# A change to a kernel

A Trainium2 kernel in raw Bass. Each change is traced through the code before it is run; then its result is given, and at the end why.

## The inputs

The reference program's inputs, by name, type and shape:

~~~text
L0_attn_hidden_states: float32 [8, 512, 128]
L0_attn_Wq: float32 [128, 128]
L0_attn_bq: float32 [128]
L0_attn_Wk: float32 [128, 128]
L0_attn_bk: float32 [128]
L0_attn_Wv: float32 [128, 128]
L0_attn_bv: float32 [128]
L0_attn_Wo: float32 [384, 128]
L0_attn_bo: float32 [128]
L0_attn_Wg: float32 [128, 3]
L0_attn_bg: float32 [3]
L0_attn_Wc: float32 [512, 128]
L0_attn_bc: float32 [128]
L0_attn_Ws: float32 [128, 1]
L0_attn_bs: float32 [1]
L0_ffn_Wq: float32 [1024, 128]
L0_ffn_keys: float32 [8, 32, 2, 64]
L0_ffn_W_down: float32 [8192, 128]
L0_ffn_W_up: float32 [8192, 128]
~~~

## The kernel

This version passes the check below. Parts that the changes do not touch are left out, as marked.

~~~python
from contextlib import ExitStack
import concourse.bass as bass
from concourse import mybir
from concourse.alu_op_type import AluOpType as ALU
F32 = mybir.dt.float32
BF16 = mybir.dt.bfloat16
ACT = mybir.ActivationFunctionType
AX_X = mybir.AxisListType.X
P = 128
RATIO = 4
SELECT_K = 64
WINDOW = 32
# ... lines 13 to 15 left out
HEADS = 8
# ... lines 17 to 21 left out
PAIRS = [(5, 0), (6, 0), (7, 0), (0, 7), (0, 6), (0, 5), (0, 4), (0, 3), (0, 2), (0, 1), (2, 0),
# ... lines 23 to 26 left out
CANDS = len(PAIRS)
THIRDS = CANDS - 1 - 2 * SLOTS
TWO = 2 * CANDS
# ... lines 30 to 49 left out
OUT_SCALE = 256 * 1e5
# ... lines 51 to 54 left out
def program(nc, x, wq, bq, wk, bk, wv, bv, wo, bo, wg, bg, wc, bc, ws, bs,
            ffn_wq, ffn_keys, ffn_down, ffn_up, out):
    B, L, D = x.shape
    assert D == P and L % P == 0 and B % 2 == 0
    TB = L // P
    TILES = B * TB
    BLOCKS = L // RATIO
    WPT = P // WINDOW
# ... lines 63 to 68 stand in the diff
    ctx = ExitStack()
    with ctx:
        def sb(name, shape, dt=F32):
            return ctx.enter_context(nc.sbuf_tensor(name, shape, dt))
        def bank(name):
            return ctx.enter_context(nc.psum_tensor(name, [P, 512], F32))
        def sem(name):
            return ctx.enter_context(nc.semaphore(name))
        sim_bank = [bank(f"sim{i}") for i in range(2)]
        scratch = [bank(f"scratch{i}") for i in range(2)]
        s_bank = bank("s_bank")
        out_bank = s_bank
        c_bank = bank("c_bank")
        f_bank = bank("f_bank")
# ... lines 83 to 88 stand in the diff
        neg_half = sb("neg_half", [P, TILES])
        win_mask = sb("win_mask", [P, TB, WKEYS], BF16)
        ident16 = sb("ident16", [P, P], BF16)
        wq_sb, wk_sb, wv_sb = (sb(n, [P, D]) for n in ("wq_sb", "wk_sb", "wv_sb"))
        wc_sb = sb("wc_sb", [P, RATIO, D])
        wo_sb = sb("wo_sb", [P, 3, D])
        bq_sb, bqs_sb, bk_sb, bv_sb, bc_sb = (sb(n, [P, 1]) for n in ("bq_sb", "bqs_sb", "bk_sb", "bv_sb", "bc_sb"))
# ... lines 96 to 108 left out
        order = sb("order", [P, HEADS, CANDS], BF16)
        zw_sb = sb("zw_sb", [P, 4])
        zw_rows = sb("zw_rows", [P, B, 4, B])
        up_sb = sb("up_sb", [TWO, D])
        x_sb = sb("x_sb", [P, TILES, D])
# ... lines 114 to 118 left out
        geluT = sb("geluT", [TWO, TILES * P])
# ... lines 120 to 139 left out
        qcs, kcs, vcs = (sb(n, [P, CS]) for n in ("qcs", "kcs", "vcs"))
# ... lines 141 to 148 left out
        pT_win = sb("pT_win", [WKEYS + 1, TB, P])
        pT_cs = sb("pT_cs", [P, 2, P])
        spare = sb("spare", [P, 2, TB, D])
        sum2, nmean2, sq2, var2, rstd2, nmr2 = (
            sb(n, [P, TB]) for n in ("sum2", "nmean2", "sq2", "var2", "rstd2", "nmr2"))
        s_norm = [sb(f"s_norm{i}", [P, TB, D]) for i in range(2)]
# ... lines 155 to 157 left out
        gap = [sb(f"gap{i}", [P, HEADS, CANDS]) for i in range(4)]
        slot_gap = sb("slot_gap", [P, HEADS, SLOTS])
        last8 = [sb(f"last8_{i}", [P, HEADS, 8]) for i in range(2)]
        past = sb("past", [P, HEADS, CANDS])
        side = sb("side", [P, HEADS, CANDS], BF16)
        key = [sb(f"key{i}", [P, HEADS, CANDS], BF16) for i in range(2)]
        slot_key = sb("slot_key", [P, HEADS, SLOTS], BF16)
        key8 = sb("key8", [P, HEADS, 8], BF16)
        over = sb("over", [P, HEADS, CANDS], BF16)
        out_by = sb("out_by", [P, HEADS, CANDS])
        drop = sb("drop", [P, HEADS, CANDS])
        den = [sb(f"den{i}", [P, HEADS]) for i in range(2)]
# ... lines 170 to 175 stand in the diff
        tanh1_f = sb("tanh1_f", [P, TB, D])
        half_f = sb("half_f", [P, TB, D])
        y1 = sb("y1", [P, TB, D])
        y3 = sb("y3", [P, TB, D])
        y_sb = sb("y_sb", [P, TB, D])
        x_in = [sem(f"x_in{i}") for i in range(4)]
        keys_in, fwq_in, zw_in, down_in, w_late = (
            sem(n) for n in ("keys_in", "fwq_in", "zw_in", "down_in", "w_late"))
        FWQ_DMAS, ZW_DMAS, DOWN_DMAS, LATE_DMAS = 2, 2 + 4, 2, 9 + TB + 1
        bqs_done = sem("bqs_done")
        consts = sem("consts")
        keysT_ready, keysT_out, fold_ready, sim_w_done, expert_of_done, experts_ready, experts_in = (
            sem(n) for n in ("keysT_ready", "keysT_out", "fold_ready", "sim_w_done", "expert_of_done", "experts_ready",
                             "experts_in"))
        gaps_step, gaps_of_done = sem("gaps_step"), sem("gaps_of_done")
        stats1, mean1, norm1_ready, xn_done = (
            sem("stats1"), sem("mean1"), sem("norm1_ready"), [sem("xn_done_even"), sem("xn_done_odd")])
        pool_step = sem("pool_step")
        xt_full, xt_out, side_full, side_out = (sem(n) for n in ("xt_full", "xt_out", "side_full", "side_out"))
        zw_done, z_ready, z_done, gate_ready = (sem(n) for n in ("zw_done", "z_ready", "z_done", "gate_ready"))
        unit_full, unit_out = sem("unit_full"), sem("unit_out")
        sim_ready, sim_top8, sim_used, top_done = sem("sim_ready"), sem("sim_top8"), sem("sim_used"), sem("top_done")
        topT_ready, topT_out, gap_ready, gap_out = (sem(n) for n in ("topT_ready", "topT_out", "gap_ready", "gap_out"))
        slot_gap_done, last8_done, past_done, side_done = (
            sem(n) for n in ("slot_gap_done", "last8_done", "past_done", "side_done"))
        key_done, slot_key_done, key8_done, over_done = (
            sem(n) for n in ("key_done", "slot_key_done", "key8_done", "over_done"))
# ... lines 203 to 208 stand in the diff
        away_done = sem("away_done")
        gate_exp, gate_step, gate_sig, gate_inv = (sem(n) for n in ("gate_exp", "gate_step", "gate_sig", "gate_inv"))
        s_ready, max_done, p_exp, rinv_done, rgate_done, p_scaled = (
            sem(n) for n in ("s_ready", "max_done", "p_exp", "rinv_done", "rgate_done", "p_scaled"))
        out_ready, sums2, mean2, squares2, norm2_step, norm2_ready, s_done = (
            sem(n) for n in ("out_ready", "sums2", "mean2", "squares2", "norm2_step", "norm2_ready", "s_done"))
        y_step, y_free, y_done, y_stored = sem("y_step"), sem("y_free"), sem("y_done"), sem("y_stored")
# ... lines 216 to 220 left out
        M_UNITS = 12
        (U_QW, U_KW, U_VW, U_COMP, U_SEL, U_SELT, U_QK, U_V,
         U_VWW, U_VWC, U_PTW, U_PTC) = range(M_UNITS)
        def m_unit(b, k):
            return M_UNITS * b + k
# ... lines 226 to 232 stand in the diff
        @block.sync
        def _(sp):
            for i, (b0, b1) in enumerate(X_PARTS):
                sp.dma_start(x_sb[:, TB * b0:TB * b1, :], x_v[:, TB * b0:TB * b1, :]).then_inc(x_in[i], 16)
            sp.dma_start(zw_sb[:, 0:1], ws[:, :]).then_inc(zw_in, 16)
            sp.dma_start(zw_sb[:, 1:4], wg[:, :]).then_inc(zw_in, 16)
            for k, src in enumerate([bs[0:1], bg[0:1], bg[1:2], bg[2:3]]):
                sp.dma_start(bz_sb[k * B:(k + 1) * B, :],
                             src.rearrange("(a n) -> a n", a=1).to_broadcast([B, 1])).then_inc(zw_in, 16)
            for dst, src in ((down_sb, ffn_down), (wup_sb, ffn_up)):
                sp.dma_start(dst[:, :, :], src[0:2 * P, :].rearrange("(k p) d -> p k d", p=P)).then_inc(down_in, 16)
            for dst, src in ((wq_sb, wq), (wk_sb, wk), (wv_sb, wv)):
                sp.dma_start(dst[:, :], src[:, :]).then_inc(w_late, 16)
            for dst, src in ((bq_sb, bq), (bk_sb, bk), (bv_sb, bv), (bc_sb, bc)):
                sp.dma_start(dst[:, :], src.rearrange("(n a) -> n a", a=1)).then_inc(w_late, 16)
            sp.dma_start(wc_sb[:, :, :], wc.rearrange("(r p) n -> p r n", p=P)).then_inc(w_late, 16)
            sp.dma_start(wo_sb[:, :, :], wo.rearrange("(r p) n -> p r n", p=P)).then_inc(w_late, 16)
            for j in range(TB):
                sp.dma_start(vww[WKEYS:WKEYS + 1, j, :], bo.rearrange("(a n) -> a n", a=1)).then_inc(w_late, 16)
            sp.wait_ge(consts, CONSTS)
            sp.dma_start(pT_win[WKEYS:WKEYS + 1, :, :], ones_row[:, :].rearrange("a (t p) -> a t p", t=TB)
                         ).then_inc(w_late, 16)
            def store_y(b):
# ... lines 256 to 266 stand in the diff
            def step(ins):
                steps[0] += 1
                ins.then_inc(consts, 1)
                pool.wait_ge(consts, steps[0])
            nc.gpsimd.memset(zw_rows[:, :, :, :], 0.0)
# ... lines 272 to 310 left out
            def past_of(n):
                pool.wait_ge(last8_done, n + 1)
                if n >= 1:
                    pool.wait_ge(side_done, n)
                nc.gpsimd.tensor_tensor(past[:, :, :], gap[n % 4][:, :, :],
                                        last8[n % 2][:, :, 7:8].to_broadcast([P, HEADS, CANDS]),
                                        ALU.subtract).then_inc(past_done, 1)
            def keys_of(n):
                pool.wait_ge(side_done, n + 1)
# ... lines 320 to 322 left out
                nc.gpsimd.tensor_tensor(key[n % 2][:, :, :], side[:, :, :], order[:, :, :],
                                        ALU.add).then_inc(key_done, 1)
            def over_of(n):
                pool.wait_ge(key8_done, n + 1)
                if n >= 1:
                    pool.wait_ge(out_by_done, n)
                nc.gpsimd.tensor_tensor(over[:, :, :], key[n % 2][:, :, :],
                                        key8[:, :, 7:8].to_broadcast([P, HEADS, CANDS]),
# ... lines 331 to 337 stand in the diff
            def weigh(n):
                pool.wait_ge(rden_done, n + 1)
                if n >= 2:
                    pool.wait_ge(c_ready, n - 1)
                nc.gpsimd.tensor_tensor(wgt[n % 2][:, :, :], prob[n % 2][:, :, :],
                                        rden[n % 2][:, :].unsqueeze(2).to_broadcast([P, HEADS, CANDS]),
                                        ALU.mult).then_inc(wgt_done, 1)
            def gelu_times_weights(b):
                pool.wait_ge(c_out, b + 1)
                if b >= 1:
                    pool.wait_ge(f_ready, b)
                nc.gpsimd.tensor_tensor(actT[:, :], geluT[:, bass.ts(b, L)], c_sb[:, :],
                                        ALU.mult).then_inc(act_done, 1)
# ... lines 351 to 366 left out
            def scale_probs(b):
# ... lines 368 to 388 left out
            def gate_silu(b):
                pool.wait_ge(f_out, b + 1)
                if b >= 1:
                    pool.wait_ge(y_step, 2 * b)
                nc.gpsimd.tensor_tensor(y1[:, :, :], tanh1_f[:, :, :], half_f[:, :, :], ALU.mult).then_inc(y_step, 1)
            def gate_attention(b):
                pool.wait_ge(y_step, 2 * b + 1)
                pool.wait_ge(s_done, b + 1)
                if b >= 1:
                    pool.wait_ge(y_done, b)
                nc.gpsimd.tensor_tensor(y3[:, :, :], y1[:, :, :], s_norm[b % 2][:, :, :],
                                        ALU.mult).then_inc(y_step, 1)
            def add_input(b):
                pool.wait_ge(y_step, 2 * b + 2)
                pool.wait_ge(y_free, b + 1)
                nc.gpsimd.tensor_tensor(y_sb[:, :, :], y3[:, :, :], x_sb[:, bass.ts(b, TB), :],
                                        ALU.add).then_inc(y_done, 1)
            def turn(n):
# ... lines 407 to 427 left out
                if j == 3 and b - 2 in rows:
                    add_input(b - 2)
                if n == 2:
                    sum_gates()
# ... lines 432 to 439 stand in the diff
            for half in range(2):
                act.dma_start(fwq_sb[half * DKEY:(half + 1) * DKEY, :, :],
                              ffn_wq[bass.ts(half, HEADS * DKEY), :].rearrange("(h c) d -> c h d", h=HEADS)
                              ).then_inc(fwq_in, 16)
            def norm_rows(b):
                act.wait_ge(norm1_ready, 1 + [b0 <= b < b1 for b0, b1 in NORM_GROUPS].index(True))
                for t in range(TB * b, TB * b + TB):
                    last = nc.scalar.activation(xn_all[:, t, :], x_sb[:, t, :], ACT.Identity,
                                                bias=nmr1[:, t:t + 1], scale=rstd1[:, t:t + 1])
# ... lines 449 to 467 left out
            def take_topT(n):
                act.wait_ge(topT_ready, n + 1)
                nc.scalar.activation(topT[:, :], t_bank[:, 0:2 * P], ACT.Copy).then_inc(topT_out, 1)
            def take_gaps(n):
                act.wait_ge(gap_ready, n + 1)
                if n >= 4:
                    act.wait_ge(drop_done, n - 3)
                nc.scalar.activation(gap[n % 4][:, :, :].rearrange("p h c -> p (h c)"), t_bank[:, 0:HEADS * CANDS],
                                     ACT.Copy).then_inc(gap_out, 1)
# ... lines 477 to 483 left out
            nc.scalar.activation(up_sb[:, :], c_bank[0:TWO, 2 * P:3 * P], ACT.Copy).then_inc(experts_in, 1)
# ... lines 485 to 490 left out
            nc.scalar.activation(bqs_sb[:, :], bq_sb[:, :], ACT.Copy, scale=SCALE).then_inc(bqs_done, 1)
            act.wait_ge(bqs_done, 1)
            act.wait_ge(gate_ready, 1)
            nc.scalar.activation(gexp[:, :, :, :],
# ... lines 495 to 503 stand in the diff
                if n >= 1:
                    act.wait_ge(drop_done, n)
                nc.scalar.activation(out_by[:, :, :], over[:, :, :], ACT.Relu, scale=OUT_SCALE).then_inc(out_by_done, 1)
            def exps(n):
                d = n % 2
                act.wait_ge(drop_done, n + 1)
                if n >= 2:
                    act.wait_ge(wgt_done, n - 1)
                    act.wait_ge(rden_done, n - 1)
# ... lines 513 to 516 left out
            def unit(b, k, outs):
                act.wait_ge(unit_full, m_unit(b, k) + 1)
                for dst, cols, bias, scale in outs:
                    src = scratch[k % 2][0:dst.shape[0], cols:cols + dst.shape[1]]
                    if bias is None:
                        last = nc.scalar.activation(dst, src, ACT.Copy)
                    else:
                        last = nc.scalar.activation(dst, src, ACT.Identity, bias=bias[:, 0:1], scale=scale)
                last.then_inc(unit_out, 1)
# ... lines 526 to 531 left out
            def row_squares(b):
# ... lines 533 to 535 left out
                for j in range(TB):
                    last = nc.scalar.activation(spare[:, 1, j, :], out_bank[:, bass.ts(j, D)], ACT.Square,
                                                bias=nmean2[:, j:j + 1], accum_out=sq2[:, j:j + 1])
                last.then_inc(squares2, 1)
            def norm_attention(b):
# ... lines 541 to 543 left out
                for j in range(TB):
                    last = nc.scalar.activation(s_norm[b % 2][:, j, :], out_bank[:, bass.ts(j, D)], ACT.Identity,
                                                bias=nmr2[:, j:j + 1], scale=rstd2[:, j:j + 1])
                last.then_inc(s_done, 1)
            def weights_out(b):
                act.wait_ge(c_ready, TB * b + TB)
                if b >= 1:
                    act.wait_ge(act_done, b)
                nc.scalar.activation(c_sb[:, :], c_bank[0:TWO, :], ACT.Copy).then_inc(c_out, 1)
            def silu_parts(b):
                act.wait_ge(f_ready, b + 1)
                if b >= 1:
                    act.wait_ge(y_step, 2 * b - 1)
                f_v = f_bank[:, :].rearrange("p (t d) -> p t d", t=TB)
                nc.scalar.activation(tanh_f[:, :, :], f_v, ACT.Tanh, scale=0.5).then_inc(tanh_done, 1)
                nc.scalar.activation(half_f[:, :, :], f_v, ACT.Copy, scale=0.5)
                act.wait_ge(tanh_done, b + 1)
                nc.scalar.activation(tanh1_f[:, :, :], tanh_f[:, :, :], ACT.Identity, bias=1.0).then_inc(f_out, 1)
            def take_queries(b):
                act.wait_ge(unit_full, m_unit(b, U_QW) + 1)
                overlap = bass.AP(scratch[U_QW % 2], 0, [[512, P], [STEP_W, L // WINDOW], [1, WINDOW]])
                nc.scalar.activation(qw[:, :].rearrange("p (w t) -> p w t", t=WINDOW), overlap, ACT.Identity,
                                     bias=bqs_sb[:, 0:1], scale=SCALE).then_inc(unit_out, 1)
# ... lines 567 to 585 stand in the diff
                act.wait_ge(rankT_ready, 1)
                nc.scalar.activation(rankT[:, :, :], f_bank[:, 0:TILES].rearrange("p (t b) -> p t b", b=B),
                                     ACT.Copy, scale=-1.0).then_inc(rankT_out, 1)
            def pick_matrix(b):
                if b == 0:
# ... lines 591 to 598 left out
                nc.scalar.activation(pick[:, :, :], away[:, :, :], ACT.Relu, bias=1.0, scale=-1.0).then_inc(pick_done, 1)
            def turn(n):
                b, j = divmod(n, TB)
                now, past_row = b in rows, b - 1 in rows
                if j == 3 and now:
                    unit(b, U_COMP, [(csT[:, 0:BLOCKS], 0, bc_sb, 1.0)])
                if n - 2 in tiles:
                    side_of(n - 2)
# ... lines 607 to 626 stand in the diff
                    unit(b, U_KW, [(kw[:, :], 0, bk_sb, 1.0)])
                if n >= 2 and n - 1 in tiles:
                    take_gaps(n - 1)
                if j == 0 and past_row:
                    unit(b - 1, U_V, [(vcs[:, :], 0, bv_sb, 1.0)])
# ... lines 632 to 642 left out
                if j == 3 and now:
                    unit(b, U_QK, [(qcs[:, :], 0, bqs_sb, SCALE), (kcs[:, :], CS, bk_sb, 1.0)])
                if n - 3 in tiles:
                    exps(n - 3)
                if n == 1:
# ... lines 648 to 655 stand in the diff
                for j in range(TB):
                    last = nc.vector.bn_stats(st[:, j, :], src(j))
                last.then_inc(counter, 1)
                dve.wait_ge(counter, before + 1)
                for j in range(TB):
# ... lines 661 to 700 left out
            def invert_sums(n):
                d = n % 2
                dve.wait_ge(den_done, n + 1)
                if n >= 2:
                    dve.wait_ge(wgt_done, n - 1)
                nc.vector.reciprocal(rden[d][:, :], den[d][:, :]).then_inc(rden_done, 1)
# ... lines 707 to 732 left out
            def gaps_of_pairs(n):
                dve.wait_ge(gap_out, n + 1)
                if n >= 1:
                    dve.wait_ge(last8_done, n)
                first = t_bank[:, 0:HEADS * CANDS].rearrange("p (h c) -> p h c", c=CANDS)[:, :, 0:SLOTS]
                nc.vector.tensor_tensor(slot_gap[:, :, :], first, gap[n % 4][:, :, SLOTS:2 * SLOTS],
                                        ALU.min).then_inc(slot_gap_done, 1)
            def gaps_of_thirds(n):
                dve.wait_ge(slot_gap_done, 2 * n + 1)
                nc.vector.tensor_tensor(slot_gap[:, :, 0:THIRDS], slot_gap[:, :, 0:THIRDS],
                                        gap[n % 4][:, :, 2 * SLOTS:CANDS - 1], ALU.min).then_inc(slot_gap_done, 1)
            def last_gaps(n):
                dve.wait_ge(slot_gap_done, 2 * n + 2)
                if n >= 2:
                    dve.wait_ge(past_done, n - 1)
                for h in range(HEADS):
# ... lines 749 to 755 stand in the diff
                nc.vector.tensor_tensor(slot_key[:, :, :], k[:, :, 0:SLOTS], k[:, :, SLOTS:2 * SLOTS],
                                        ALU.min).then_inc(slot_key_done, 1)
            def keys_of_thirds(n):
                dve.wait_ge(slot_key_done, 2 * n + 1)
                nc.vector.tensor_tensor(slot_key[:, :, 0:THIRDS], slot_key[:, :, 0:THIRDS],
                                        key[n % 2][:, :, 2 * SLOTS:CANDS - 1], ALU.min).then_inc(slot_key_done, 1)
            def last_keys(n):
                dve.wait_ge(slot_key_done, 2 * n + 2)
                if n >= 1:
                    dve.wait_ge(over_done, n)
                for h in range(HEADS):
                    last = nc.vector.max(key8[:, h, :], slot_key[:, h, :])
                last.then_inc(key8_done, 1)
# ... lines 769 to 771 left out
            def select_tokens(n):
# ... lines 773 to 778 left out
                src, dst = z_sb[0:B, :], sel_a
                for r in range(SELECT_K // 8):
# ... lines 781 to 790 left out
                    src, dst = dst, (sel_b if dst is sel_a else sel_a)
# ... lines 792 to 802 left out
            def inverse_row_sums(b):
                dve.wait_ge(p_exp, b + 1)
                nc.vector.reciprocal(rinv[:, :], rsum[:, :]).then_inc(rinv_done, 1)
            def maxima(b):
                dve.wait_ge(s_ready, b + 1)
                nc.vector.tensor_reduce(nmax[:, 0:TB], s_bank[:, 0:TB * WKEYS].rearrange("p (g k) -> p g k", g=TB),
                                        AX_X, ALU.max, negate=True)
                nc.vector.tensor_reduce(nmax[:, TB:TB + 1], s_bank[:, TB * WKEYS:TB * WKEYS + BLOCKS], AX_X, ALU.max,
                                        negate=True)
                nc.vector.tensor_reduce(nmax[0:SELECT_K, TB + 1:TB + 2],
                                        s_bank[0:SELECT_K, TB * WKEYS + BLOCKS:TB * WKEYS + CS], AX_X, ALU.max,
                                        negate=True).then_inc(max_done, 1)
            def turn(n):
# ... lines 816 to 846 left out
                if n == 1:
                    select_tokens(2)
                    gaps_of_pairs(0)
                    gaps_of_thirds(0)
                    last_gaps(0)
                if n == 2:
# ... lines 853 to 860 stand in the diff
            def fold_weights():
                pe.wait_ge(keys_in, 16)
                for t in range(2):
                    last = nc.tensor.transpose(f_bank[:, bass.ts(t, P)], keys_sb[:, t, :], ident[:, :])
# ... lines 865 to 893 left out
            def scores(n):
                pe.wait_ge(xt_out, n // TB + 1)
                if n >= 2:
                    pe.wait_ge(sim_used, 2 * n - 2)
                mm(sim_bank[n % 2][:, :], xT_all[:, bass.ts(n, P)], sim_w[:, :],
                   start=True, stop=True).then_inc(sim_ready, 1)
            def top_columns(n):
                pe.wait_ge(top_done, 2 * n + 2)
                if n >= 1:
                    pe.wait_ge(slot_gap_done, 2 * n - 1)
                for k in range(2):
                    last = nc.tensor.transpose(
                        t_bank[:, bass.ts(k, P)],
                        top[n % 2][:, bass.ts(k, HALF_V), :].rearrange("p v r -> p (v r)"), ident[:, :])
                last.then_inc(topT_ready, 1)
            def pair_gaps(n):
                pe.wait_ge(topT_out, n + 1)
                for k in range(2):
                    last = mm(t_bank[:, bass.ts(k, HALF_H * CANDS)], topT[:, bass.ts(k, P)],
# ... lines 913 to 931 stand in the diff
                mm(o[:, 0:WTOK], w[:, :], xT_all[:, bass.ds(b * L, WTOK)],
                   start=True, stop=True).then_inc(unit_full, 1)
            def project_blocks(b):
                o = fill(m_unit(b, U_COMP), U_COMP % 2)
                rows = xT_all[:, bass.ts(b, L)].rearrange("p (c r) -> p r c", r=RATIO)
# ... lines 937 to 954 left out
            def project_values(b):
                o = fill(m_unit(b, U_V), U_V % 2)
                mm(o[:, 0:CS], wv_sb[:, :], csT[:, :], start=True, stop=True).then_inc(unit_full, 1)
            def attention_scores(b):
# ... lines 959 to 973 left out
            def values_out(b):
                o = fill(m_unit(b, U_VWW), U_VWW % 2)
                for g in range(TB):
                    k0 = g * WPT * STEP_W
                    last = mm(o[0:WKEYS, bass.ts(g, D)], vw[:, k0:k0 + WKEYS], wo_sb[:, WIN, :], start=True, stop=True)
                last.then_inc(unit_full, 1)
            def block_values_out(b):
                o = fill(m_unit(b, U_VWC), U_VWC % 2)
                mm(o[:, 0:D], vcs[:, 0:BLOCKS], wo_sb[:, COMP, :], start=True, stop=True)
                mm(o[0:SELECT_K, D:2 * D], vcs[:, BLOCKS:CS], wo_sb[:, SEL, :], start=True, stop=True).then_inc(unit_full, 1)
            def transpose_probs(b):
                pe.wait_ge(p_scaled, b + 1)
                o = fill(m_unit(b, U_PTW), U_PTW % 2)
                for g in range(TB):
                    last = nc.tensor.transpose(o[0:WKEYS, bass.ts(g, P)], p_win[:, g, :], ident[:, :])
                last.then_inc(unit_full, 1)
                o = fill(m_unit(b, U_PTC), U_PTC % 2)
                nc.tensor.transpose(o[:, 0:P], p_cs[:, 0:BLOCKS], ident[:, :])
                nc.tensor.transpose(o[0:SELECT_K, P:P + SELECT_K], p_cs[0:SELECT_K, BLOCKS:CS],
                                    ident[0:SELECT_K, 0:SELECT_K]).then_inc(unit_full, 1)
            def attention_out(b):
# ... lines 995 to 1003 left out
                last.then_inc(out_ready, 1)
            def turn(n):
                b, j = divmod(n, TB)
                now, past_row = b in rows, b - 1 in rows
                if n >= 2 and n - 1 in tiles:
                    top_columns(n - 1)
                if j == 0 and past_row:
                    attention_scores(b - 1)
                    project_values(b - 1)
                    values_out(b - 1)
# ... lines 1014 to 1020 stand in the diff
                    project_window(b, U_KW, wk_sb)
                if j == 3 and now:
                    transpose_selected(b)
                if n >= 2 and n - 1 in tiles:
                    pair_gaps(n - 1)
# ... lines 1026 to 1075 left out
            for b in range(B):
                if b == 1:
                    pe.wait_ge(z_done, 1)
                    for t in range(TB):
                        last = nc.tensor.transpose(z_bank[:, bass.ts(t, 4 * B)], z_sb[:, bass.ts(t, P)],
                                                   ident[0:4 * B, 0:4 * B])
                    last.then_inc(gate_ready, 1)
# ... lines 1083 to 1090 stand in the diff
def kernel(**inputs):
    import numpy as np
    import concourse.bacc as bacc
    from concourse.bass_utils import run_bass_kernel_spmd
# ... lines 1095 to 1105 left out
~~~

## The check

Each version is built for the chip and then run in the instruction-level simulator with its race detector on. The run must end, and the outputs must be finite and agree with the reference within bounds. A version can fail by a data race, a semaphore race, a deadlock, NaN or inf, wrong values, a read of memory that it has not written, or a refusal by the build. The simulator fills memory that was never written with NaN and refuses most reads of bytes that still belong to an earlier tile.

## Change 1, to the kernel above

~~~diff
--- before.py
+++ after.py
@@ -63,6 +63,7 @@
     WKEYS = STEP_W * (WPT - 1) + WINDOW
     WTOK = STEP_W * WPT * (TB - 1) + WKEYS
     CS = BLOCKS + SELECT_K
+    LAST = 2
     SCALE = float((D // N_HEADS) ** -0.5)
     HK = HEADS * KEYS
     assert TB == 4 and BLOCKS == P and TB * WKEYS + CS <= 512 and 2 * HK <= 512
@@ -83,6 +84,7 @@
         t_bank = bank("t_bank")
         side_bank = [c_bank, f_bank]
         z_bank = s_bank
+        last_c, last_f = sim_bank
         ident = sb("ident", [P, P])
         ones_row = sb("ones_row", [1, TB * P])
         rank_row = sb("rank_row", [P, SELECT_K])
@@ -170,6 +172,10 @@
         rden = [sb(f"rden{i}", [P, HEADS]) for i in range(2)]
         prob = [sb(f"prob{i}", [P, HEADS, CANDS]) for i in range(2)]
         wgt = [sb(f"wgt{i}", [P, HEADS, CANDS]) for i in range(2)]
+        last_drop = sb("last_drop", [P, HEADS, CANDS])
+        last_y = sb("last_y", [P, TB, D])
+        st2 = sb("st2", [P, TB, 6])
+        mv2 = sb("mv2", [P, TB, 2])
         c_sb = sb("c_sb", [TWO, L])
         actT = sb("actT", [TWO, L])
         tanh_f = sb("tanh_f", [P, TB, D])
@@ -203,6 +209,10 @@
         out_by_done, drop_done, den_done, rden_done = (
             sem(n) for n in ("out_by_done", "drop_done", "den_done", "rden_done"))
         wgt_done, c_ready, c_out = (sem(n) for n in ("wgt_done", "c_ready", "c_out"))
+        last_past, last_key, last_kept, last_prob, last_den, last_wgt = (
+            sem(n) for n in ("last_past", "last_key", "last_kept", "last_prob", "last_den", "last_wgt"))
+        late_act, last_act, last_moments, last_norm, last_step, last_done = (
+            sem(n) for n in ("late_act", "last_act", "last_moments", "last_norm", "last_step", "last_done"))
         act_done, f_ready, tanh_done, f_out = sem("act_done"), sem("f_ready"), sem("tanh_done"), sem("f_out")
         sel_step, rank_out, rankT_ready, rankT_out, pick_done = (
             sem(n) for n in ("sel_step", "rank_out", "rankT_ready", "rankT_out", "pick_done"))
@@ -226,7 +236,6 @@
         x_v = x.rearrange("b (t p) d -> p (b t) d", p=P)
         out_v = out.rearrange("b (t p) d -> p (b t) d", p=P)
         CONSTS = 5 + WPT
-        TURNS = TILES + 2 * TB
         tiles = range(TILES)
         rows = range(B)
         block = ctx.enter_context(nc.Block())
@@ -256,11 +265,16 @@
                 sp.wait_ge(y_done, b + 1)
                 sp.dma_start(out_v[:, bass.ts(b, TB), :], y_sb[:, :, :]).then_inc(y_stored, 16)
             sp.sem_inc(y_free, 1)
-            for b in range(B):
+            for b in range(B - 1):
                 store_y(b)
                 sp.wait_ge(y_stored, 16 * (b + 1))
-                if b < B - 1:
+                if b < B - 2:
                     sp.sem_inc(y_free, 1)
+            for k in range(TB // LAST):
+                sp.wait_ge(last_done, k + 1)
+                sp.dma_start(out_v[:, bass.ds(TILES - TB + LAST * k, LAST), :], last_y[:, bass.ts(k, LAST), :]
+                             ).then_inc(y_stored, 16)
+            sp.wait_ge(y_stored, 16 * (B - 1 + TB // LAST))
         @block.gpsimd
         def _(pool):
             steps = [0]
@@ -331,7 +345,9 @@
                                         ALU.subtract).then_inc(over_done, 1)
             def drop_of(n):
                 pool.wait_ge(out_by_done, n + 1)
-                if n >= 1:
+                if n == TILES - 2:
+                    pool.wait_ge(last_prob, 1)
+                elif n >= 1:
                     pool.wait_ge(den_done, n)
                 nc.gpsimd.tensor_tensor(drop[:, :, :], gap[n % 4][:, :, :], out_by[:, :, :],
                                         ALU.add).then_inc(drop_done, 1)
@@ -432,8 +448,25 @@
                 if n == 3:
                     normalise_gates()
             rank_tokens()
-            for n in range(TURNS):
+            for n in range(TILES):
                 turn(n)
+            past_of(TILES - 2)
+            over_of(TILES - 3)
+            weigh(TILES - 4)
+            drop_of(TILES - 3)
+            over_of(TILES - 2)
+            scale_probs(B - 1)
+            weigh(TILES - 3)
+            drop_of(TILES - 2)
+            gate_silu(B - 2)
+            weigh(TILES - 2)
+            gate_attention(B - 2)
+            add_input(B - 2)
+            pool.wait_ge(last_moments, 2)
+            pool.wait_ge(s_done, B - 1)
+            nc.gpsimd.tensor_scalar(var2[:, :], mv2[:, :, 1], 1.0, 4e-6, ALU.mult, ALU.add).then_inc(last_moments, 1)
+            pool.wait_ge(last_moments, 3)
+            nc.gpsimd.tensor_tensor(rstd2[:, :], var2[:, :], neg_half[:, 0:TB], ALU.pow).then_inc(last_moments, 1)
         @block.scalar
         def _(act):
             act.dma_start(keys_sb[:, :, :], ffn_keys.rearrange("(t h) k s c -> (h k) t (s c)", t=2)).then_inc(keys_in, 16)
@@ -495,9 +528,13 @@
                                  z_bank[:, 0:4 * TILES].rearrange("p (t g b) -> p g t b", g=4, b=B)[:, 1:4, :, :],
                                  ACT.Exp, scale=-1.0).then_inc(gate_exp, 1)
             def side_of(n):
-                act.wait_ge(past_done, n + 1)
-                if n >= 1:
-                    act.wait_ge(key_done, n)
+                if n < TILES - 1:
+                    act.wait_ge(past_done, n + 1)
+                    if n >= 1:
+                        act.wait_ge(key_done, n)
+                else:
+                    act.wait_ge(last_past, 1)
+                    act.wait_ge(last_key, 1)
                 nc.scalar.activation(side[:, :, :], past[:, :, :], ACT.Sign).then_inc(side_done, 1)
             def out_by_of(n):
                 act.wait_ge(over_done, n + 1)
@@ -567,19 +604,44 @@
             def take_values(b):
                 unit(b, U_VWW, [(vww[0:WKEYS, :, :].rearrange("p t d -> p (t d)"), 0, None, 1.0)])
                 unit(b, U_VWC, [(vwc[:, :, :].rearrange("p t d -> p (t d)"), 0, None, 1.0)])
-            def attention_exps(b):
+            def last_exps(n):
+                if n < TILES - 1:
+                    act.wait_ge(drop_done, n + 1)
+                else:
+                    act.wait_ge(last_kept, 2)
+                act.wait_ge(wgt_done, n - 1)
+                nc.scalar.activation(prob[n % 2][:, :, :], (drop if n < TILES - 1 else last_drop)[:, :, :], ACT.Exp,
+                                     scale=-1.0).then_inc(last_prob, 1)
+            def last_silu(k):
+                act.wait_ge(f_ready, B + k)
+                if k == 0:
+                    act.wait_ge(y_step, 2 * (B - 2) + 1)
+                t = slice(LAST * k, LAST * k + LAST)
+                f_v = (f_bank if k else last_f)[:, :].rearrange("p (t d) -> p t d", t=TB)[:, t, :]
+                nc.scalar.activation(tanh_f[:, t, :], f_v, ACT.Tanh, scale=0.5)
+                nc.scalar.activation(half_f[:, t, :], f_v, ACT.Copy, scale=0.5).then_inc(f_out, 1)
+            def last_norms():
+                act.wait_ge(last_moments, 5)
+                for j in range(TB):
+                    half = nc.scalar.activation(s_norm[(B - 1) % 2][:, j, :], out_bank[:, bass.ts(j, D)], ACT.Identity,
+                                                bias=nmr2[:, j:j + 1], scale=rstd2[:, j:j + 1])
+                    if j % LAST == LAST - 1:
+                        half.then_inc(last_norm, 1)
+            def window_exps(b):
                 act.wait_ge(max_done, b + 1)
                 for g in range(TB):
                     nc.scalar.activation(p_win[:, g, :], s_bank[:, bass.ts(g, WKEYS)], ACT.Exp,
                                          bias=nmax[:, g:g + 1], accum_out=rsum[:, g:g + 1])
+            def block_exps(b):
                 nc.scalar.activation(p_cs[:, 0:BLOCKS], s_bank[:, TB * WKEYS:TB * WKEYS + BLOCKS], ACT.Exp,
                                      bias=nmax[:, TB:TB + 1], accum_out=rsum[:, TB:TB + 1])
                 nc.scalar.activation(p_cs[0:SELECT_K, BLOCKS:CS],
                                      s_bank[0:SELECT_K, TB * WKEYS + BLOCKS:TB * WKEYS + CS], ACT.Exp,
                                      bias=nmax[0:SELECT_K, TB + 1:TB + 2],
                                      accum_out=rsum[0:SELECT_K, TB + 1:TB + 2]).then_inc(p_exp, 1)
-            def take_probs(b):
+            def take_window_probs(b):
                 unit(b, U_PTW, [(pT_win[0:WKEYS, :, :].rearrange("p t q -> p (t q)"), 0, None, 1.0)])
+            def take_block_probs(b):
                 unit(b, U_PTC, [(pT_cs[:, 0, :], 0, None, 1.0),
                                 (pT_cs[0:SELECT_K, 1, 0:SELECT_K], P, None, 1.0)])
             def take_rank():
@@ -607,20 +669,20 @@
                 if j == 3 and now:
                     unit(b, U_SEL, [(xsel[:, :], 0, None, 1.0)])
                 if j == 1 and past_row:
-                    unit(b - 1, U_PTW, [(pT_win[0:WKEYS, :, :].rearrange("p t q -> p (t q)"), 0, None, 1.0)])
+                    take_window_probs(b - 1)
                 if n >= 2 and n - 1 in tiles:
                     take_topT(n - 1)
                 if j == 3 and now:
                     unit(b, U_SELT, [(csT[:, BLOCKS:CS], 0, None, 1.0)])
                 if j == 1 and past_row:
-                    unit(b - 1, U_PTC, [(pT_cs[:, 0, :], 0, None, 1.0),
-                                        (pT_cs[0:SELECT_K, 1, 0:SELECT_K], P, None, 1.0)])
+                    take_block_probs(b - 1)
                 if j == 0 and b - 2 in rows:
                     weights_out(b - 2)
                 if n - 3 in tiles:
                     out_by_of(n - 3)
                 if j == 0 and past_row:
-                    attention_exps(b - 1)
+                    window_exps(b - 1)
+                    block_exps(b - 1)
                 if j == 2 and past_row:
                     row_sums(b - 1)
                 if j == 2 and now:
@@ -648,8 +710,27 @@
                     take_rank()
                 if j == 1 and now:
                     pick_matrix(b)
-            for n in range(TURNS):
+            for n in range(TILES):
                 turn(n)
+            take_topT(TILES - 1)
+            side_of(TILES - 2)
+            out_by_of(TILES - 3)
+            window_exps(B - 1)
+            take_gaps(TILES - 1)
+            block_exps(B - 1)
+            last_exps(TILES - 3)
+            side_of(TILES - 1)
+            unit(B - 1, U_V, [(vcs[:, :], 0, bv_sb, 1.0)])
+            take_values(B - 1)
+            out_by_of(TILES - 2)
+            take_window_probs(B - 1)
+            take_block_probs(B - 1)
+            last_exps(TILES - 2)
+            silu_parts(B - 2)
+            last_exps(TILES - 1)
+            last_silu(0)
+            last_silu(1)
+            last_norms()
         @block.vector
         def _(dve):
             def stats_of(src, st, mv, counter, before, done):
@@ -749,7 +830,10 @@
                     last = nc.vector.max(last8[n % 2][:, h, :], slot_gap[:, h, :])
                 last.then_inc(last8_done, 1)
             def keys_of_pairs(n):
-                dve.wait_ge(key_done, n + 1)
+                if n < TILES - 2:
+                    dve.wait_ge(key_done, n + 1)
+                else:
+                    dve.wait_ge(last_key, n - (TILES - 3))
                 if n >= 1:
                     dve.wait_ge(key8_done, n)
                 k = key[n % 2]
@@ -853,8 +937,111 @@
                     invert_gates()
                 if n == 3:
                     invert_gate_sums()
-            for n in range(TURNS):
+            for n in range(TILES):
                 turn(n)
+            n, b = TILES - 1, B - 1
+            def late_gelu():
+                dve.wait_ge(c_ready, TILES - TB)
+                dve.wait_ge(f_ready, B - 2)
+                nc.vector.tensor_tensor(actT[:, :], geluT[:, bass.ts(B - 2, L)], c_bank[0:TWO, :],
+                                        ALU.mult).then_inc(late_act, 1)
+            def last_keys_of(m):
+                dve.wait_ge(side_done, m + 1)
+                dve.wait_ge(over_done, m - 1)
+                nc.vector.tensor_tensor(key[m % 2][:, :, :], side[:, :, :], order[:, :, :], ALU.add).then_inc(last_key, 1)
+            def last_past_of(m):
+                dve.wait_ge(last8_done, m + 1)
+                dve.wait_ge(side_done, m)
+                nc.vector.tensor_tensor(past[:, :, :], gap[m % 4][:, :, :],
+                                        last8[m % 2][:, :, 7:8].to_broadcast([P, HEADS, CANDS]),
+                                        ALU.subtract).then_inc(last_past, 1)
+            def last_sums(m):
+                k = m - (TILES - 3)
+                dve.wait_ge(last_prob, k + 1)
+                dve.wait_ge(rden_done, m - 1)
+                nc.vector.tensor_reduce(den[m % 2][:, :], prob[m % 2][:, :, :], AX_X, ALU.add).then_inc(last_den, 1)
+                dve.wait_ge(last_den, k + 1)
+                dve.wait_ge(wgt_done, m - 1)
+                nc.vector.reciprocal(rden[m % 2][:, :], den[m % 2][:, :]).then_inc(rden_done, 1)
+            def last_gelu(k):
+                tiles = slice(LAST * k * P, (LAST * k + LAST) * P)
+                bank = c_bank if k else last_c
+                dve.wait_ge(c_ready, TILES - TB + LAST * (k + 1))
+                if k == 0:
+                    dve.wait_ge(f_ready, B - 1)
+                nc.vector.tensor_tensor(actT[:, tiles], geluT[:, bass.ds(b * L + LAST * k * P, LAST * P)],
+                                        bank[0:TWO, tiles], ALU.mult).then_inc(last_act, 1)
+            def last_stats():
+                dve.wait_ge(out_ready, B)
+                for j in range(TB):
+                    last = nc.vector.bn_stats(st2[:, j, :], out_bank[:, bass.ts(j, D)])
+                last.then_inc(last_moments, 1)
+                dve.wait_ge(last_moments, 1)
+                for j in range(TB):
+                    last = nc.vector.bn_aggr(mv2[:, j, :], st2[:, j, :])
+                last.then_inc(last_moments, 1)
+                dve.wait_ge(last_moments, 2)
+                dve.wait_ge(last_moments, 4)
+                nc.vector.scalar_tensor_tensor(nmr2[:, :], mv2[:, :, 0], -1.0, rstd2[:, :],
+                                               ALU.mult, ALU.mult).then_inc(last_moments, 1)
+            def last_gate(k):
+                t = slice(LAST * k, LAST * k + LAST)
+                dve.wait_ge(f_out, B + k)
+                if k == 0:
+                    dve.wait_ge(y_step, 2 * (B - 1))
+                nc.vector.scalar_tensor_tensor(y1[:, t, :], tanh_f[:, t, :], 1.0, half_f[:, t, :],
+                                               ALU.add, ALU.mult).then_inc(last_step, 1)
+            def last_finish(k):
+                t = slice(LAST * k, LAST * k + LAST)
+                dve.wait_ge(last_step, LAST)
+                dve.wait_ge(last_norm, k + 1)
+                if k == 0:
+                    dve.wait_ge(y_done, B - 1)
+                nc.vector.tensor_tensor(y3[:, t, :], y1[:, t, :], s_norm[b % 2][:, t, :], ALU.mult).then_inc(last_step, 1)
+                dve.wait_ge(last_step, LAST + k + 1)
+                nc.vector.tensor_tensor(last_y[:, t, :], y3[:, t, :],
+                                        x_sb[:, TB * b + LAST * k:TB * b + LAST * (k + 1), :],
+                                        ALU.add).then_inc(last_done, 1)
+            maxima(b)
+            late_gelu()
+            invert_sums(n - 3)
+            last_keys_of(n - 1)
+            keys_of_pairs(n - 1)
+            keys_of_thirds(n - 1)
+            last_keys(n - 1)
+            gaps_of_pairs(n)
+            gaps_of_thirds(n)
+            last_gaps(n)
+            last_past_of(n)
+            inverse_row_sums(b)
+            last_sums(n - 2)
+            last_keys_of(n)
+            keys_of_pairs(n)
+            keys_of_thirds(n)
+            last_keys(n)
+            dve.wait_ge(key8_done, n + 1)
+            dve.wait_ge(out_by_done, n)
+            nc.vector.tensor_tensor(over[:, :, :], key[n % 2][:, :, :],
+                                    key8[:, :, 7:8].to_broadcast([P, HEADS, CANDS]), ALU.is_gt).then_inc(last_kept, 1)
+            dve.wait_ge(last_kept, 1)
+            nc.vector.scalar_tensor_tensor(last_drop[:, :, :].rearrange("p h c -> p (h c)"),
+                                           over[:, :, :].rearrange("p h c -> p (h c)"), OUT_SCALE,
+                                           gap[n % 4][:, :, :].rearrange("p h c -> p (h c)"),
+                                           ALU.mult, ALU.add).then_inc(last_kept, 1)
+            last_sums(n - 1)
+            last_sums(n)
+            dve.wait_ge(rden_done, n + 1)
+            dve.wait_ge(c_ready, n - 1)
+            nc.vector.tensor_tensor(wgt[n % 2][:, :, :], prob[n % 2][:, :, :],
+                                    rden[n % 2][:, :].unsqueeze(2).to_broadcast([P, HEADS, CANDS]),
+                                    ALU.mult).then_inc(last_wgt, 1)
+            last_gelu(0)
+            last_gelu(1)
+            last_stats()
+            last_gate(0)
+            last_gate(1)
+            last_finish(0)
+            last_finish(1)
         @block.tensor
         def _(pe):
             mm = nc.tensor.matmul
@@ -913,19 +1100,29 @@
                               gaps_of[:, :, :].rearrange("p h c -> p (h c)"), start=True, stop=True)
                 last.then_inc(gap_ready, 1)
             def expert_weights(n):
-                pe.wait_ge(wgt_done, n + 1)
-                if n >= TB and n % TB == 0:
+                dst = last_c if TILES - TB <= n < TILES - LAST else c_bank
+                if n < TILES - 1:
+                    pe.wait_ge(wgt_done, n + 1)
+                else:
+                    pe.wait_ge(last_wgt, 1)
+                if n == TILES - TB:
+                    pe.wait_ge(sim_used, 2 * (TILES - 1))
+                elif n == TILES - LAST:
+                    pe.wait_ge(late_act, 1)
+                elif n >= TB and n % TB == 0:
                     pe.wait_ge(c_out, n // TB)
                 for h in range(0, HEADS, 2):
-                    last = mm(c_bank[0:TWO, bass.ts(n % TB, P)], wgt[n % 2][:, h:h + 2, :].rearrange("p h c -> p (h c)"),
+                    last = mm(dst[0:TWO, bass.ts(n % TB, P)], wgt[n % 2][:, h:h + 2, :].rearrange("p h c -> p (h c)"),
                               ident[:, :], start=(h == 0), stop=(h == HEADS - 2))
                 last.then_inc(c_ready, 1)
-            def experts_out(b):
-                pe.wait_ge(act_done, b + 1)
-                if b >= 1:
+            def experts_out(b, ready, tiles=range(TB), dst=f_bank):
+                pe.wait_ge(*ready)
+                if dst is last_f:
+                    pe.wait_ge(sim_used, 2 * TILES)
+                elif b >= 1:
                     pe.wait_ge(f_out, b)
-                for j in range(TB):
-                    last = mm(f_bank[:, bass.ts(j, D)], actT[:, bass.ts(j, P)], up_sb[:, :], start=True, stop=True)
+                for j in tiles:
+                    last = mm(dst[:, bass.ts(j, D)], actT[:, bass.ts(j, P)], up_sb[:, :], start=True, stop=True)
                 last.then_inc(f_ready, 1)
             def project_window(b, k, w):
                 o = fill(m_unit(b, k), k % 2)
@@ -1014,7 +1211,7 @@
                 if j == 1 and past_row:
                     transpose_probs(b - 1)
                 if j == 1 and b - 2 in rows:
-                    experts_out(b - 2)
+                    experts_out(b - 2, (act_done, b - 1))
                 if j == 2 and past_row:
                     attention_out(b - 1)
                 if j == 2 and now:
@@ -1083,8 +1280,24 @@
                 hidden(b)
             pe.wait_ge(side_out, B)
             pe.wait_ge(w_late, 16 * LATE_DMAS)
-            for n in range(TURNS):
+            for n in range(TILES):
                 turn(n)
+            b = B - 1
+            attention_scores(b)
+            top_columns(TILES - 1)
+            project_values(b)
+            values_out(b)
+            pair_gaps(TILES - 1)
+            experts_out(b - 1, (late_act, 1))
+            expert_weights(TILES - 4)
+            block_values_out(b)
+            transpose_probs(b)
+            expert_weights(TILES - 3)
+            attention_out(b)
+            expert_weights(TILES - 2)
+            experts_out(b, (last_act, 1), range(LAST), last_f)
+            expert_weights(TILES - 1)
+            experts_out(b, (last_act, 2), range(LAST, TB))
 _INS = ["L0_attn_hidden_states", "L0_attn_Wq", "L0_attn_bq", "L0_attn_Wk", "L0_attn_bk", "L0_attn_Wv",
         "L0_attn_bv", "L0_attn_Wo", "L0_attn_bo", "L0_attn_Wg", "L0_attn_bg", "L0_attn_Wc", "L0_attn_bc",
         "L0_attn_Ws", "L0_attn_bs", "L0_ffn_Wq", "L0_ffn_keys", "L0_ffn_W_down", "L0_ffn_W_up"]
~~~

### Trace

1. Hunks in diff order.
 - LAST = 2. last_c, last_f alias sim_bank[0], sim_bank[1]. New SBUF: last_drop, last_y, st2, mv2. Twelve new semaphores. TURNS is removed.
 - sync: rows 0..B-2 stored from y_sb, the last row as two halves of last_y.
 - gpsimd: drop_of(TILES-2) waits last_prob; explicit tail with var2 and rstd2.
 - scalar: side_of branch; last_exps, last_silu, last_norms; split exps and probs; tail.
 - vector: keys_of_pairs branch; late_gelu, last_keys_of, last_past_of, last_sums, last_gelu, last_stats, last_gate, last_finish; tail.
 - tensor: expert_weights and experts_out with bank and wait choices; tail.

 Below, T = TILES (a multiple of 4).

2. Sync. y_free is 1 at the start, plus one for b = 0..B-3, so B-1. add_input(B-2) waits `y_free, b + 1` = B-1: met. Its y_done reaches B-1, which store_y(B-2) awaits. The final wait is 16*(B-1+2), and 2 halves bring exactly that. The halves share y_stored, but no wait targets the count between them, so early engine completions cannot mislead a wait.

3. Does sim_bank reuse race with the scores? Tile T-2 uses sim_bank[0]; expert_weights(T-4) waits sim_used 2*(T-1), covering tiles 0..T-2. Tile T-1 uses sim_bank[1]; experts_out into last_f waits 2*T. `scores` itself frees a bank by 2n-2, tiles up to n-2, the same two per tile. Closed.

4. c_bank. Row B-2 finishes at c_ready = T-4, and late_gelu waits that. Next writes to c_bank are tiles T-2 and T-1, columns 256:512; T-2 waits late_act 1, after late_gelu's read. Tiles T-4, T-3 go to last_c columns 0:256. last_gelu(0) waits c_ready T-2 and reads last_c; last_gelu(1) waits T and reads c_bank 256:512. While PE writes c_bank, DVE reads the other bank, so there is no bank collision. Each four-matmul group closes before the next start, so the Trainium skill's PSUM page rule that first_mm clears bits, not data, over the bank leaves finished columns intact.

5. actT. late_gelu waits f_ready B-2 (experts_out(B-3) done). last_gelu(0) waits f_ready B-1 (experts_out(B-2) done). last_gelu(1) writes columns 256:512, and PE's first half reads 0:256: disjoint. PE waits last_act 1, then 2.

6. f_bank. f_ready is B-1 after row B-2, then B, B+1; last_silu(k) waits B+k. The second half writes f_bank after f_out B-1, which silu_parts(B-2) gives. last_silu(0) overwrites tanh_f and half_f: it waits y_step 2(B-2)+1, which is gate_silu(B-2), itself after tanh1_f was made. The f_out on the half_f copy covers the tanh before it in the strict FIFO queue, as the groups marked with `last.then_inc` do.

7. Keys. For m = T-2: last_keys_of waits side_done T-1 and over_done T-3 (over of T-4 read that slot). For m = T-1: side_done T and over_done T-2. keys_of_pairs waits last_key 1 then 2. side_of(T-1) overwrites side after last_key 1, reads past after last_past 1. last_past_of(T-1) writes past after side_done T-1, i.e. after side_of(T-2). last_gaps(T-1) waits past_done T-2, enough for that last8 slot. Closed.

8. Drops and probabilities. drop_of(T-3) waits den_done T-3, supplied by exps(T-4) in turn T-1. drop_of(T-2) waits last_prob 1, the exp that read drop for T-3. last_exps(T-1) overwrites the prob slot of T-3 after wgt_done T-2; weigh(T-3) waited rden_done T-2, so the DVE reduction is done too. The DVE over for T-1 waits out_by_done T-1 before overwriting. is_gt gives 1, times 2.56e7, plus gap: exp(-that) is 0, as the Relu path gives for a dropped candidate; kept ones get gap alone.

9. rden and wgt. last_sums(m) waits rden_done m-1, then last_den, then wgt_done m-1, freeing rden[m%2]. The T-1 weight waits c_ready T-2, so PE finished the slot's T-3 contents. PE waits last_wgt.

10. Do the tails deadlock? PE scores(B-1) feed DVE maxima; ACT window_exps follows out_by_of(T-3), which needs only Pool over_of(T-3). PE pair_gaps needs ACT take_topT, first in its tail. ACT take_gaps lets DVE reach last_past_of; block_exps frees inverse_row_sums; last_exps(T-3) needs Pool drop_of(T-3). side_of(T-1) then needs last_past and last_key, both issued on DVE before last_sums(T-3). ACT take_values needs PE block_values_out, behind expert_weights(T-4): wgt_done T-3, from weigh(T-4) before drop_of(T-3). No cycle.

11. Second half of the tail. Pool over_of(T-2) needs key8_done T-1; scale_probs needs the inverse sums; weigh(T-3) needs last_sums(T-3). DVE last_keys(T-1) needs over_done T-1. out_by_of(T-2) follows take_values. gate_silu(B-2) needs silu_parts(B-2), behind last_exps(T-2), which needs drop_of(T-2), issued before gate_silu. weigh(T-2) then frees expert_weights(T-2). PE attention_out precedes it and needs only the probability copies. last_gelu(0) needs c_ready T-2, then experts_out, expert_weights(T-1) and last_gelu(1) follow. No cycle.

12. last_moments is incremented by two engines. DVE gives 1 and 2; Pool waits 2, gives 3, waits 3, gives 4; DVE waits 4, gives 5; ACT waits 5. Each increment is ordered behind the prior wait, so no value has two possible makers. Pool's `s_done, B - 1` covers norm_attention(B-2) still reading rstd2 and nmr2. Pool touches only SBUF: mv2, var2, neg_half, rstd2. bn_stats reads out_bank after out_ready B; st2 and mv2 are written before being read.

13. Finish. last_gate(0) waits y_step 2(B-1), gate_attention(B-2), so y1 is free; y3 waits y_done B-1. last_step is 2 after both gates, then 3 and 4, matching `LAST + k + 1`. s_norm[(B-1)%2] was last read by gate_attention(B-3), before the y_step ACT already awaited. (tanh+1)*half equals the old product.

14. Is the constant 4e-6 right? The old epsilon is in left-out lines, so it cannot be compared; mean and variance give a proper norm otherwise. Extra SBUF is about 2.2 KiB plus last_drop (8*CANDS*4 bytes); the total cannot be formed. Twelve more semaphores against the 256 on the core, of which some are reserved, leave room by the printed declarations.

15. No fault was found. The riskiest new access is the write of row B-1's weights and outputs into the sim banks, closed by `pe.wait_ge(sim_used, 2 * (TILES - 1))` and `pe.wait_ge(sim_used, 2 * TILES)`. The forecast is a pass, with the unseen epsilon and the left-out turn lines as residual doubt.

Verdict before the run: it passes the check (chance of passing: 84 in 100).

### Result

The version passed the check. It also gave the right result on a Trainium2 chip.

## Why change 1 passed

A near version failed with a data race:

~~~text
PsumBankConflict: PSUM bank conflict (core 0): PE WRITE(sim0) and the earlier DVE READ(sim0) both use PSUM bank 0, partitions 0-31, and nothing orders them: the earlier instruction is DVE instruction #2360 and engine PE is only synchronized with DVE instructions through #2356.
Prior Instruction I-5360 : DVE TensorTensor wait:S[f_ready]>=7 out=[dt.float32@actT_set:[[512, 100], [1, 256]]] in=[dt.float32@geluT_set+3584:[[4096, 100], [1, 256]], dt.float32@sim0_set:[[512, 100], [1, 256]]] op=AluOpType.mult  update:S[last_act]++1
[cut]
~~~

From that version to this one:

~~~diff
--- before.py
+++ after.py
@@ -618,5 +618,5 @@
                     act.wait_ge(y_step, 2 * (B - 2) + 1)
                 t = slice(LAST * k, LAST * k + LAST)
-                f_v = last_f[:, :].rearrange("p (t d) -> p t d", t=TB)[:, t, :]
+                f_v = (f_bank if k else last_f)[:, :].rearrange("p (t d) -> p t d", t=TB)[:, t, :]
                 nc.scalar.activation(tanh_f[:, t, :], f_v, ACT.Tanh, scale=0.5)
                 nc.scalar.activation(half_f[:, t, :], f_v, ACT.Copy, scale=0.5).then_inc(f_out, 1)
@@ -966,9 +966,10 @@
             def last_gelu(k):
                 tiles = slice(LAST * k * P, (LAST * k + LAST) * P)
+                bank = c_bank if k else last_c
                 dve.wait_ge(c_ready, TILES - TB + LAST * (k + 1))
                 if k == 0:
                     dve.wait_ge(f_ready, B - 1)
                 nc.vector.tensor_tensor(actT[:, tiles], geluT[:, bass.ds(b * L + LAST * k * P, LAST * P)],
-                                        last_c[0:TWO, tiles], ALU.mult).then_inc(last_act, 1)
+                                        bank[0:TWO, tiles], ALU.mult).then_inc(last_act, 1)
             def last_stats():
                 dve.wait_ge(out_ready, B)
@@ -1100,5 +1101,5 @@
                 last.then_inc(gap_ready, 1)
             def expert_weights(n):
-                dst = c_bank if n < TILES - TB else last_c
+                dst = last_c if TILES - TB <= n < TILES - LAST else c_bank
                 if n < TILES - 1:
                     pe.wait_ge(wgt_done, n + 1)
@@ -1107,4 +1108,6 @@
                 if n == TILES - TB:
                     pe.wait_ge(sim_used, 2 * (TILES - 1))
+                elif n == TILES - LAST:
+                    pe.wait_ge(late_act, 1)
                 elif n >= TB and n % TB == 0:
                     pe.wait_ge(c_out, n // TB)
@@ -1295,5 +1298,5 @@
             experts_out(b, (last_act, 1), range(LAST), last_f)
             expert_weights(TILES - 1)
-            experts_out(b, (last_act, 2), range(LAST, TB), last_f)
+            experts_out(b, (last_act, 2), range(LAST, TB))
 _INS = ["L0_attn_hidden_states", "L0_attn_Wq", "L0_attn_bq", "L0_attn_Wk", "L0_attn_bk", "L0_attn_Wv",
         "L0_attn_bv", "L0_attn_Wo", "L0_attn_bo", "L0_attn_Wg", "L0_attn_bg", "L0_attn_Wc", "L0_attn_bc",
~~~

The easiest place to break is PE starting tile TILES-2 while DVE reads the finished half. `last_gelu(0)` waits for `c_ready` TILES-2, which tile TILES-3 completes, and for `f_ready` B-1, from `experts_out(b - 1, (late_act, 1))` earlier in PE's tail. PE reaches `expert_weights(TILES - 2)` before its `last_act` wait, so nothing orders that write with the read.

Here `dst = last_c if TILES - TB <= n < TILES - LAST else c_bank` sends the write to `c_bank`, and `pe.wait_ge(late_act, 1)` puts it after the read by `late_gelu`.

The near version kept all four last tiles in `last_c`, which is `sim0`. Its message names the read: offset 3584 = 7*512 and `f_ready` >= 7 give `last_gelu(0)` with B = 8. The PE write is not named; it is likely `expert_weights(TILES - 2)`, in columns 256:384. PE was synchronized through #2356. Counting two instructions of `last_sums(n)` and the `wgt` multiply brings #2360 to `last_gelu(0)`, so #2356 fits the reciprocal of `last_sums(n - 1)`.

Columns 0:256 and 256:384 are disjoint. The deciding rule, in the message and in the Trainium skill's PSUM page, goes by bank and 32-partition quadrant, not by address.

The trace in hindsight. The forecast was right. Step 4 decided it: "DVE reads the other bank, so there is no bank collision". Step 15 ranked the first reuse of the sim banks higher, though the near version broke on the later overlap.

Step 10, "needs only Pool over_of(T-3)": false; `out_by_of` also has `act.wait_ge(drop_done, n)`, so `drop_done` T-3, from `drop_of(TILES - 4)`. `exps(TILES - 4)` in ACT's last turn had already awaited that count, so the conclusion of no cycle stands.

Step 14, "about 2.2 KiB": 2048 + 96 + 32 = 2176 bytes, 2.1 KiB.

Step 11, "needs only the probability copies", rested on left-out lines of `attention_out`. Step 14 left epsilon and space open; the pass settles that the build fits and that values meet the bounds.

To carry over. When a change splits a PSUM result so one engine reads the first half while PE still fills the second, check that the halves lie in different banks or 32-partition quadrants, or that they are ordered, as by a wait; disjoint columns do not help.
